# Four-layer graph attention network over 8192 nodes with bit-packed adjacency

A Trainium2 kernel in raw Bass, and a series of changes to it. Each change is traced through the code, then its result is given.

The kernel first streams the int32 adjacency in 16 pieces per group of 512 rows, turns each piece into 0/1 on the vector engine, and packs 16 rows into one uint16 word with matmuls into `pack_bank`, which the scalar engine copies to `bits`. Five sweeps over 16 groups then run the four layers, with two sweeps for layer 2. In a sweep the vector engine expands `bits` into `mask` chunk by chunk and forms `q` tiles in a ring of 8, and the tensor engine accumulates 64 tiles per group into one of two `acc` buffers. `outputs` and `new_rows` on the vector engine turn the previous group's `acc` into `xnew`, which the sync engine stores, while the scalar engine supplies exponentials, normalised rows and PSUM copies. Order between engines comes from explicit semaphores, and semaphore waits also stand between dependent instructions of the vector engine itself.

## The inputs

The reference program's inputs, by name, type and shape:

~~~text
x: float32 [8192, 128]
adj: int32 [8192, 8192]
L0_gnn_W: float32 [128, 128]
L0_gnn_a: float32 [256, 1]
L1_gnn_W: float32 [128, 128]
L1_gnn_a: float32 [256, 1]
L2_gnn_W: float32 [128, 128]
L2_gnn_a: float32 [256, 1]
L3_gnn_W: float32 [128, 128]
L3_gnn_a: float32 [256, 1]
~~~

## The kernel

This version passes the check below.

~~~python
from contextlib import ExitStack
import numpy as np
import concourse.bass as bass
from concourse import mybir
P = 128
F = 128
N = 8192
BLOCKS = 4
W = P * BLOCKS
GROUPS = N // W
KT = N // P
CHUNKS = 4
JC = KT // CHUNKS
WORDS = W // 16
RING = 8
AJ = 4
PIECES = KT // AJ
ADJ_RING = 4
VRING = 2
ONE = 0x4000
MASK_VALUE = 2.0
ALPHA = 0.2
EPS = 1e-5
THR = 1e-4
BIG = 2.0 ** 60
LN_SHIFT = 43
F32 = mybir.dt.float32
BF16 = mybir.dt.bfloat16
U16 = mybir.dt.uint16
I32 = mybir.dt.int32
ALU = mybir.AluOpType
ACT = mybir.ActivationFunctionType
AX = mybir.AxisListType
RMAX = bass.bass_isa.ReduceOp.max
SWEEPS = [(0, "full"), (1, "full"), (2, "count"), (2, "kept"), (3, "full")]
class Group:
    def __init__(self, half, parity):
        self.half, self.parity = half, parity
        self.value = half * 2 + parity
def every_group(eng, body, tail):
    body(Group(0, 0), None, True)
    with eng.Fori(0, GROUPS // 2 - 1) as p:
        body(Group(p, 1), Group(p, 0), True)
        body(Group(p + 1, 0), Group(p, 1), True)
    body(Group(GROUPS // 2 - 1, 1), Group(GROUPS // 2 - 1, 0), False)
    tail(Group(GROUPS // 2 - 1, 1))
class Chain:
    def __init__(self, eng, sem):
        self.eng, self.sem, self.base, self.n = eng, sem, 0, 0
    def at(self, base):
        self.base, self.n = base, 0
    def __call__(self, ins):
        self.n += 1
        ins.then_inc(self.sem, 1)
        self.eng.wait_ge(self.sem, self.base + self.n)
def build(nc, x, adj, ws, avs, out):
    x_rows = x.rearrange("(g q p) f -> g p q f", q=BLOCKS, p=P)
    out_rows = out.rearrange("(g q p) f -> g p q f", q=BLOCKS, p=P)
    xs = nc.dram_tensor("x_between_layers", (N, F), F32).ap()
    xs_rows = xs.rearrange("(g q p) f -> g p q f", q=BLOCKS, p=P)
    adj_pieces = adj.rearrange("(g q p) (k c) -> g k p q c", q=BLOCKS, p=P, c=AJ * P)
    with ExitStack() as ctx:
        def sb(name, shape, dt):
            return ctx.enter_context(nc.sbuf_tensor(name, shape, dt))
        def ps(name, shape):
            return ctx.enter_context(nc.psum_tensor(name, shape, F32))
        def sem(name):
            return ctx.enter_context(nc.semaphore(name))
        bits = sb("bits", [P, GROUPS, KT, WORDS], U16)
        vals = sb("vals", [P, KT, F + 1], F32)
        wh = sb("wh", [P, KT, F], F32)
        mask = sb("mask", [P, 2, JC, W], U16)
        q = sb("q", [P, RING, W], F32)
        rrow = sb("rrow", [P, 2, W], F32)
        taurow = sb("taurow", [P, 2, W], F32)
        keep = sb("keep", [P, VRING, 2, W], BF16)
        diag = sb("diag", [P, BLOCKS, P], F32)
        xin = sb("xin", [P, BLOCKS, F], F32)
        xnew = sb("xnew", [P, BLOCKS, F], F32)
        e = sb("e", [P, BLOCKS, F], F32)
        hT = sb("hT", [P, BLOCKS, F], F32)
        w_sb = sb("w_sb", [P, 4, F], F32)
        a_sb = sb("a_sb", [P, 4, 2], F32)
        wa = sb("wa", [P, 4, 2], F32)
        ident = sb("ident", [P, P], F32)
        ones = sb("ones", [P, P], F32)
        nth = sb("nth", [P, P], F32)
        packer = sb("packer", [P, BLOCKS, WORDS], BF16)
        mean = sb("mean", [P, F], F32)
        s = sb("s", [P, 2, KT], F32)
        smax = sb("smax", [P, 1], F32)
        S = sb("S", [P, 1], F32)
        shift = sb("shift", [P, 2], F32)
        R = sb("R", [P, KT], F32)
        D = sb("D", [P, KT], F32)
        r = sb("r", [P, KT], F32)
        tau = sb("tau", [P, KT], F32)
        t1 = sb("t1", [P, KT], F32)
        t2 = sb("t2", [P, KT], F32)
        sbig = sb("sbig", [P, KT], F32)
        valid = sb("valid", [P, KT], F32)
        validb = sb("validb", [P, KT], BF16)
        den = sb("den", [P, KT], F32)
        cnt = sb("cnt", [P, KT], F32)
        kappa = sb("kappa", [P, KT], F32)
        den4 = sb("den4", [P, BLOCKS], F32)
        none4 = sb("none4", [P, BLOCKS], F32)
        rec4 = sb("rec4", [P, BLOCKS], F32)
        stats = sb("stats", [P, BLOCKS, 6], F32)
        mean2 = sb("mean2", [P, BLOCKS], F32)
        ve = sb("ve", [P, BLOCKS], F32)
        sd = sb("sd", [P, BLOCKS], F32)
        rs = sb("rs", [P, BLOCKS], F32)
        rt = sb("rt", [P, BLOCKS], F32)
        nm = sb("nm", [P, BLOCKS], F32)
        acc = [ps(f"acc{k}", [P, 2, 512]) for k in range(2)]
        ps_bc = ps("ps_bc", [P, 512])
        ps_tr = ps("ps_tr", [P, 512])
        ps_wh = ps("ps_wh", [P, 512])
        ps_s = ps("ps_s", [P, 512])
        o, h, wT = xnew, e, hT
        adj_int = mask[:, :, :, :].rearrange("p a b c -> p (a b c)").bitcast(I32).rearrange(
            "p (n q c) -> p n q c", n=ADJ_RING, q=BLOCKS)
        adj_bf = q[:, :, :].rearrange("p a b -> p (a b)").bitcast(BF16).rearrange(
            "p (n q c) -> p n q c", n=ADJ_RING, q=BLOCKS)
        mask_bf = mask[:, :, :, :].rearrange("p a b c -> p (a b c)").bitcast(BF16).rearrange(
            "p (a b c) -> p a b c", a=2, b=JC)
        pack_bank = [acc[k // 2][:, k % 2, :] for k in range(4)]
        consts_ready = sem("consts_ready")
        weights_in = sem("weights_in")
        wT_done = sem("wT_done")
        wT_copied = sem("wT_copied")
        wa_done = sem("wa_done")
        wa_copied = sem("wa_copied")
        adj_in = [sem(f"adj_in{k}") for k in range(ADJ_RING)]
        adj_binary = sem("adj_binary")
        adj_packed = sem("adj_packed")
        bits_ready = sem("bits_ready")
        mask_ready = sem("mask_ready")
        q_ready = sem("q_ready")
        q_used = sem("q_used")
        acc_free = sem("acc_free")
        diag_ready = sem("diag_ready")
        row_done = sem("row_done")
        row_ready = sem("row_ready")
        keep_ready = sem("keep_ready")
        keep_used = sem("keep_used")
        mask_kept = sem("mask_kept")
        var_ready = [sem(f"var_ready{k}") for k in range(4)]
        sd_ready = [sem(f"sd_ready{k}") for k in range(4)]
        norm_ready = [sem(f"norm_ready{k}") for k in range(4)]
        h_ready = [sem(f"h_ready{k}") for k in range(4)]
        tr_done = [sem(f"tr_done{k}") for k in range(4)]
        hT_ready = [sem(f"hT_ready{k}") for k in range(4)]
        wh_done = [sem(f"wh_done{k}") for k in range(4)]
        wh_ready = [sem(f"wh_ready{k}") for k in range(4)]
        ln_chain = [sem(f"ln_chain{k}") for k in range(4)]
        out_chain = [sem(f"out_chain{k}") for k in range(5)]
        elu_arg = [sem(f"elu_arg{k}") for k in range(4)]
        elu_exp = [sem(f"elu_exp{k}") for k in range(4)]
        x_new = [sem(f"x_new{k}") for k in range(4)]
        x_in = [[sem(f"x_in{k}_{b}") for b in range(2)] for k in range(5)]
        x_out = [[sem(f"x_out{k}_{b}") for b in range(2)] for k in range(4)]
        smax_ready = sem("smax_ready")
        S_ready = sem("S_ready")
        mean_done = sem("mean_done")
        shift_ready = sem("shift_ready")
        exps_ready = sem("exps_ready")
        vals_ready = sem("vals_ready")
        edge_chain = sem("edge_chain")
        log_arg = sem("log_arg")
        log_ready = sem("log_ready")
        rows_of = [1, 1, 1, 2, 1]
        rows_before = [sum(rows_of[:k]) * GROUPS for k in range(5)]
        mean_index = {0: 0, 1: 1, 3: 2}
        CONSTS = 5 + 16
        block = ctx.enter_context(nc.Block())
        @block.sync
        def _(sp):
            for k in range(4):
                sp.dma_start(w_sb[:, k, :], ws[k]).then_inc(weights_in, 16)
                for c in range(2):
                    sp.dma_start(a_sb[:, k, c:c + 1], avs[k][c * F:(c + 1) * F, :]).then_inc(weights_in, 16)
            def load_rows(k, src, g):
                sp.dma_start(xin[:, :, :], src[g.value]).then_inc(x_in[k][g.parity], 16)
            def pieces(g):
                for k in range(PIECES):
                    if k == 3:
                        sp.wait_ge(h_ready[0], g.value)
                        load_rows(4, x_rows, g)
                    slot = k % ADJ_RING
                    sp.wait_ge(adj_binary, g.value * PIECES + (k + 1 - ADJ_RING))
                    sp.dma_start(adj_int[:, slot, :, :], adj_pieces[g.value, k]).then_inc(adj_in[slot], 16)
            def pieces_first():
                g = Group(0, 0)
                load_rows(4, x_rows, g)
                for k in range(PIECES):
                    slot = k % ADJ_RING
                    if k >= ADJ_RING:
                        sp.wait_ge(adj_binary, k + 1 - ADJ_RING)
                    sp.dma_start(adj_int[:, slot, :, :], adj_pieces[0, k]).then_inc(adj_in[slot], 16)
            pieces_first()
            pieces(Group(0, 1))
            with sp.Fori(1, GROUPS // 2) as p:
                pieces(Group(p, 0))
                pieces(Group(p, 1))
            for k in range(4):
                src = x_rows if k == 0 else xs_rows
                dst = out_rows if k == 3 else xs_rows
                if k == 0:
                    sp.wait_ge(h_ready[0], GROUPS)
                load_rows(k, src, Group(0, 0))
                def store(g, load_next):
                    sp.wait_ge(x_new[k], g.value + 1)
                    sp.dma_start(dst[g.value], xnew[:, :, :]).then_inc(x_out[k][g.parity], 16)
                    if load_next:
                        sp.wait_ge(x_out[k][g.parity], g.half * 16 + 16)
                        load_rows(k, src, Group(g.half + g.parity, 1 - g.parity))
                with sp.Fori(0, GROUPS // 2 - 1) as p:
                    store(Group(p, 0), True)
                    store(Group(p, 1), True)
                store(Group(GROUPS // 2 - 1, 0), True)
                store(Group(GROUPS // 2 - 1, 1), False)
                for b in range(2):
                    sp.wait_ge(x_out[k][b], 16 * (GROUPS // 2))
        @block.gpsimd
        def _(pool):
            nc.gpsimd.memset(ident[:, :], 0.0).then_inc(consts_ready, 1)
            nc.gpsimd.memset(packer[:, :, :], 0.0).then_inc(consts_ready, 1)
            nc.gpsimd.memset(ones[:, :], 1.0).then_inc(consts_ready, 1)
            nc.gpsimd.memset(nth[:, :], 1.0 / N).then_inc(consts_ready, 1)
            pool.wait_ge(consts_ready, 4)
            nc.gpsimd.affine_select(out=ident[:, :], in_=ident[:, :], compare_op=ALU.not_equal, fill=1.0,
                                    base=0, pattern=[[-1, P]], channel_multiplier=1).then_inc(consts_ready, 1)
            step = 5
            for b in range(BLOCKS):
                for m in range(4):
                    nc.gpsimd.affine_select(out=packer[:, b, :], in_=packer[:, b, :], compare_op=ALU.not_equal,
                                            fill=float(2 ** (4 * b + m)), base=-WORDS * m,
                                            pattern=[[-1, WORDS]], channel_multiplier=1).then_inc(consts_ready, 1)
                    step += 1
                    pool.wait_ge(consts_ready, step)
            for k in range(4):
                pool.wait_ge(smax_ready, k + 1)
                nc.gpsimd.partition_all_reduce(S[:, :], smax[:, :], P, RMAX).then_inc(S_ready, 1)
        @block.vector
        def _(dve):
            edge = Chain(dve, edge_chain)
            LN_STEPS = 9
            def stats_of(k, xt, g):
                ln = Chain(dve, ln_chain[k])
                ln.at(g.value * LN_STEPS)
                for b in range(BLOCKS):
                    last = nc.vector.bn_stats(stats[:, b, :], xt[:, b, :])
                ln(last)
                nc.vector.tensor_tensor(mean2[:, :], stats[:, :, 1], stats[:, :, 4], ALU.add)
                nc.vector.tensor_tensor(ve[:, :], stats[:, :, 2], stats[:, :, 5], ALU.add)
                ln(nc.vector.tensor_tensor(rt[:, :], stats[:, :, 1], stats[:, :, 4], ALU.subtract))
                ln(nc.vector.tensor_tensor(rt[:, :], rt[:, :], rt[:, :], ALU.mult))
                ln(nc.vector.scalar_tensor_tensor(ve[:, :], rt[:, :], F / 4.0, ve[:, :], ALU.mult, ALU.add))
                nc.vector.tensor_scalar(ve[:, :], ve[:, :], 1.0 / F, EPS, ALU.mult, ALU.add)\
                    .then_inc(var_ready[k], 1)
            def scales_of(k, g):
                ln = Chain(dve, ln_chain[k])
                ln.at(g.value * LN_STEPS + 4)
                dve.wait_ge(sd_ready[k], g.value + 1)
                ln(nc.vector.reciprocal(rs[:, :], sd[:, :]))
                ln(nc.vector.tensor_tensor(rt[:, :], rs[:, :], rs[:, :], ALU.mult))
                ln(nc.vector.tensor_tensor(rt[:, :], rt[:, :], ve[:, :], ALU.mult))
                ln(nc.vector.tensor_scalar(rt[:, :], rt[:, :], -0.5, 1.5, ALU.mult, ALU.add))
                ln(nc.vector.tensor_tensor(rs[:, :], rs[:, :], rt[:, :], ALU.mult))
                assert ln.n == LN_STEPS - 4
                nc.vector.scalar_tensor_tensor(nm[:, :], mean2[:, :], -0.5, rs[:, :], ALU.mult, ALU.mult)\
                    .then_inc(norm_ready[k], 1)
            dve.wait_ge(consts_ready, CONSTS)
            def binary(g, first):
                for k in range(PIECES):
                    slot = k % ADJ_RING
                    dve.wait_ge(adj_in[slot], (g.value * (PIECES // ADJ_RING) + (k // ADJ_RING + 1)) * 16)
                    if not first or k >= ADJ_RING:
                        dve.wait_ge(adj_packed, g.value * PIECES + (k + 1 - ADJ_RING))
                    nc.vector.tensor_scalar(adj_bf[:, slot, :, :], adj_int[:, slot, :, :], 0, None, ALU.is_gt)\
                        .then_inc(adj_binary, 1)
                    if k == 4:
                        dve.wait_ge(x_in[4][g.parity], g.half * 16 + 16)
                        stats_of(0, xin[:, :, :], g)
                    if k == 8:
                        scales_of(0, g)
            binary(Group(0, 0), True)
            binary(Group(0, 1), False)
            with dve.Fori(1, GROUPS // 2) as p:
                binary(Group(p, 0), False)
                binary(Group(p, 1), False)
            dve.wait_ge(adj_packed, GROUPS * PIECES)
            def diagonal(sw, g, n):
                if n < rows_of[sw]:
                    col = [r, tau][n]
                    before = rows_of[sw] * g.value + (rows_before[sw] + n)
                    if not isinstance(before, int) or before > 0:
                        dve.wait_ge(row_done, before)
                    for b in range(BLOCKS):
                        last = nc.vector.tensor_scalar(diag[:, b, :], ident[:, :],
                                                       col[:, bass.ds(g.value * BLOCKS + b, 1)], None, ALU.mult)
                    last.then_inc(diag_ready, 1)
            def start_of_layer(k):
                dve.wait_ge(wh_ready[k], GROUPS)
                nc.vector.tensor_reduce(smax[:, :], s[:, 1, :], AX.X, ALU.max).then_inc(smax_ready, 1)
                if k == 2:
                    edge(nc.vector.tensor_reduce(t1[:, :], wh[:, :, :], AX.X, ALU.add))
                    edge(nc.vector.tensor_scalar(valid[:, :], t1[:, :], 0.0, None, ALU.not_equal))
                    edge(nc.vector.tensor_copy(validb[:, :], valid[:, :]))
                    nc.vector.tensor_scalar(sbig[:, :], s[:, 1, :], BIG, None, ALU.mult)
                dve.wait_ge(S_ready, k + 1)
                first = nc.vector.tensor_scalar(shift[:, 0:1], S[:, :], ALPHA - 1.0, None, ALU.mult)
                if k == 0:
                    first.then_inc(acc_free, 1)
                nc.vector.tensor_scalar(shift[:, 1:2], S[:, :], -ALPHA, None, ALU.mult)
                nc.vector.tensor_scalar(t2[:, :], s[:, 0, :], S[:, 0:1], 0.0, ALU.add, ALU.max)\
                    .then_inc(shift_ready, 1)
                dve.wait_ge(exps_ready, k + 1)
                if k == 2:
                    edge(nc.vector.tensor_tensor(D[:, :], D[:, :], valid[:, :], ALU.mult))
                diagonal([0, 1, 2, 4][k], Group(0, 0), 0)
                nc.vector.tensor_copy(vals[:, :, F], D[:, :])
                for c in range(CHUNKS):
                    t = slice(c * JC, (c + 1) * JC)
                    nc.vector.tensor_tensor(vals[:, t, 0:F], wh[:, t, :],
                                            D[:, t].rearrange("p (t o) -> p t o", o=1).broadcast_to([P, JC, F]),
                                            ALU.mult).then_inc(vals_ready, 1)
                if k != 2:
                    dve.wait_ge(mean_done, mean_index[k] + 1)
                    edge(nc.vector.tensor_copy(mean[:, :], ps_s[:, 128:128 + F]))
            def thresholds():
                edge(nc.vector.tensor_scalar(t1[:, :], den[:, :], THR / MASK_VALUE * 2.0 ** LN_SHIFT,
                                             2.0 ** -60, ALU.mult, ALU.max))
                nc.vector.tensor_scalar(t2[:, :], s[:, 0, :], S[:, 0:1], None, ALU.add).then_inc(log_arg, 1)
                dve.wait_ge(log_ready, 1)
                edge(nc.vector.scalar_tensor_tensor(t2[:, :], t2[:, :], ALPHA, t2[:, :], ALU.mult, ALU.max))
                edge(nc.vector.scalar_tensor_tensor(t1[:, :], t1[:, :], -LN_SHIFT * float(np.log(2.0)), t2[:, :],
                                                    ALU.add, ALU.add))
                edge(nc.vector.scalar_tensor_tensor(t1[:, :], t1[:, :], 1.0 / ALPHA, t1[:, :], ALU.mult, ALU.min))
                edge(nc.vector.tensor_tensor(tau[:, :], t1[:, :], s[:, 0, :], ALU.subtract))
                edge(nc.vector.tensor_scalar(t1[:, :], den[:, :], 0.0, None, ALU.is_equal))
                edge(nc.vector.tensor_tensor(t1[:, :], t1[:, :], den[:, :], ALU.add))
                edge(nc.vector.reciprocal(t1[:, :], t1[:, :]))
                edge(nc.vector.scalar_tensor_tensor(kappa[:, :], cnt[:, :], 1.0 / MASK_VALUE, t1[:, :],
                                                    ALU.mult, ALU.mult))
            def column(t, i):
                return t[:, i:i + 1]
            def chunk(sw, g, c):
                kind = SWEEPS[sw][1]
                done = (g.value + sw * GROUPS) * KT + c * JC
                buf = c % 2
                if kind == "count":
                    if not isinstance(done, int) or done >= 2 * JC:
                        dve.wait_ge(q_used, done - JC)
                for b in range(16):
                    op, amount = (ALU.logical_shift_left, 14 - b) if b <= 14 else (ALU.logical_shift_right, 1)
                    last = nc.vector.tensor_scalar(
                        mask[:, buf, :, b * WORDS:(b + 1) * WORDS],
                        bits[:, g.value, c * JC:(c + 1) * JC, :], amount, ONE, op, ALU.bitwise_and)
                last.then_inc(mask_ready, 1)
                dve.wait_ge(mask_ready, (g.value + sw * GROUPS) * CHUNKS + (c + 1))
                for j in range(JC):
                    if kind == "kept" and j % 2 == 0:
                        t = g.value * (KT // 2) + (c * JC + j) // 2
                        dve.wait_ge(keep_ready, t + 1)
                        pair = mask_bf[:, buf, j:j + 2, :]
                        nc.vector.tensor_tensor(pair, pair, keep[:, ((c * JC + j) // 2) % VRING, :, :], ALU.min)\
                            .then_inc(mask_kept, 1)
                        dve.wait_ge(mask_kept, t + 1)
                    tile = done + j
                    if not isinstance(tile, int) or tile >= RING:
                        dve.wait_ge(q_used, tile + (1 - RING))
                    nc.vector.scalar_tensor_tensor(
                        q[:, j % RING, :], rrow[:, g.parity, :], column(R, c * JC + j), mask_bf[:, buf, j, :],
                        ALU.max, ALU.mult).then_inc(q_ready, 1)
            OUT_STEPS = {"full": 5, "count": 1, "kept": 2}
            def outputs(sw, g):
                k, kind = SWEEPS[sw]
                a = acc[g.parity]
                chain = Chain(dve, out_chain[sw])
                chain.at(g.value * OUT_STEPS[kind])
                dve.wait_ge(q_used, (g.value + (sw * GROUPS + 1)) * KT)
                cols = bass.ds(g.value * BLOCKS, BLOCKS)
                if kind == "count":
                    chain(nc.vector.tensor_copy(den[:, cols], a[:, 0, 0:BLOCKS]))
                    nc.vector.tensor_copy(cnt[:, cols], a[:, 0, BLOCKS:2 * BLOCKS]).then_inc(acc_free, 1)
                    dve.wait_ge(acc_free, g.value + (sw * GROUPS + 2))
                    return
                dve.wait_ge(x_in[k][g.parity], g.half * 16 + 16)
                num = a[:, :, 0:2 * (F + 1)].rearrange("p a (b f) -> p a b f", b=2)[:, :, :, 0:F]
                o4 = o[:, :, :].rearrange("p (a b) f -> p a b f", a=2)
                if kind == "full":
                    dens = a[:, :, F:2 * (F + 1):F + 1]
                    d22 = den4[:, :].rearrange("p (a b) -> p a b", a=2)
                    chain(nc.vector.tensor_copy(d22, dens))
                    chain(nc.vector.tensor_scalar(none4[:, :], den4[:, :], 0.0, None, ALU.is_equal))
                    chain(nc.vector.tensor_tensor(den4[:, :], den4[:, :], none4[:, :], ALU.add))
                    chain(nc.vector.reciprocal(rec4[:, :], den4[:, :]))
                    scale = rec4[:, :]
                else:
                    chain(nc.vector.tensor_copy(rec4[:, :], kappa[:, cols]))
                    scale = rec4[:, :]
                scale = scale.rearrange("p (a b o) -> p a b o", a=2, o=1).broadcast_to([P, 2, 2, F])
                ins = nc.vector.tensor_tensor(o4, num, scale, ALU.mult)
                ins.then_inc(acc_free, 1)
                dve.wait_ge(acc_free, g.value + (sw * GROUPS + 2))
                if kind == "full":
                    for b in range(BLOCKS):
                        last = nc.vector.scalar_tensor_tensor(o[:, b, :], mean[:, :], none4[:, b:b + 1], o[:, b, :],
                                                              ALU.mult, ALU.add)
                    chain(last)
                else:
                    chain(nc.vector.tensor_tensor(o[:, :, :], o[:, :, :], wh[:, cols, :], ALU.add))
                if k == 0:
                    nc.vector.tensor_tensor(xnew[:, :, :], xin[:, :, :], o[:, :, :], ALU.add)\
                        .then_inc(x_new[k], 1)
                else:
                    nc.vector.tensor_scalar(e[:, :, :], o[:, :, :], 0.0, None, ALU.min).then_inc(elu_arg[k], 1)
            def new_rows(sw, g):
                k, kind = SWEEPS[sw]
                if kind == "count":
                    return
                xn = xnew[:, :, :]
                if k > 0:
                    nc.vector.scalar_tensor_tensor(o[:, :, :], o[:, :, :], 0.0, xin[:, :, :],
                                                   ALU.max, ALU.add).then_inc(elu_arg[k], 1)
                    dve.wait_ge(elu_arg[k], g.value * 2 + 2)
                    dve.wait_ge(elu_exp[k], g.value + 1)
                    nc.vector.scalar_tensor_tensor(xn, e[:, :, :], -1.0, o[:, :, :], ALU.add, ALU.add)\
                        .then_inc(x_new[k], 1)
                dve.wait_ge(x_new[k], g.value + 1)
                if k < 3:
                    stats_of(k + 1, xn, g)
            def rows_scaled(sw, g):
                k, kind = SWEEPS[sw]
                if kind != "count" and k < 3:
                    scales_of(k + 1, g)
            def body(sw):
                def group(g, before, more):
                    n = rows_of[sw] * g.value + (rows_before[sw] + rows_of[sw])
                    dve.wait_ge(row_ready, n)
                    for c in range(CHUNKS):
                        chunk(sw, g, c)
                        if c == 0:
                            if before:
                                outputs(sw, before)
                            if more:
                                diagonal(sw, Group(g.half + g.parity, 1 - g.parity), 0)
                        if before and c == 1:
                            new_rows(sw, before)
                        if before and c == 2:
                            rows_scaled(sw, before)
                        if more and c == 2:
                            diagonal(sw, Group(g.half + g.parity, 1 - g.parity), 1)
                return group
            def last_tail(sw):
                def tail(g):
                    outputs(sw, g)
                    new_rows(sw, g)
                    rows_scaled(sw, g)
                return tail
            for sw, (k, kind) in enumerate(SWEEPS):
                if kind == "kept":
                    thresholds()
                    diagonal(sw, Group(0, 0), 0)
                    diagonal(sw, Group(0, 0), 1)
                else:
                    start_of_layer(k)
                every_group(dve, body(sw), last_tail(sw))
        @block.tensor
        def _(pe):
            def transposes(k, g):
                pe.wait_ge(h_ready[k], g.value + 1)
                for b in range(BLOCKS):
                    last = nc.tensor.transpose(ps_tr[:, b * P:(b + 1) * P], h[:, b, :], ident[:, :])
                last.then_inc(tr_done[k], 1)
            def project(k, g):
                pe.wait_ge(hT_ready[k], g.value + 1)
                for b in range(BLOCKS):
                    nc.tensor.matmul(ps_wh[:, b * F:(b + 1) * F], hT[:, b, :], w_sb[:, k, :], start=True, stop=True)
                for b in range(BLOCKS):
                    last = nc.tensor.matmul(ps_s[:, 2 * b:2 * b + 2], hT[:, b, :], wa[:, k, :],
                                            start=True, stop=True)
                last.then_inc(wh_done[k], 1)
            pe.wait_ge(weights_in, 16 * 12)
            pe.wait_ge(consts_ready, CONSTS)
            for k in range(4):
                last = nc.tensor.transpose(ps_tr[:, k * P:(k + 1) * P], w_sb[:, k, :], ident[:, :])
            last.then_inc(wT_done, 1)
            pe.wait_ge(wT_copied, 1)
            for k in range(4):
                last = nc.tensor.matmul(ps_s[:, 2 * k:2 * k + 2], wT[:, k, :], a_sb[:, k, :], start=True, stop=True)
            last.then_inc(wa_done, 1)
            pe.wait_ge(wa_copied, 1)
            def pack(g, first):
                for k in range(PIECES):
                    quarter, slot = k // 4, k % ADJ_RING
                    if not first and k % 4 == 0:
                        pe.wait_ge(bits_ready, g.value * 4 + (quarter - 3))
                    pe.wait_ge(adj_binary, g.value * PIECES + (k + 1))
                    for t in range(AJ):
                        at = ((k % 4) * AJ + t) * WORDS
                        for b in range(BLOCKS):
                            last = nc.tensor.matmul(pack_bank[quarter][:, at:at + WORDS],
                                                    adj_bf[:, slot, b, t * P:(t + 1) * P], packer[:, b, :],
                                                    start=(b == 0), stop=(b == BLOCKS - 1))
                    last.then_inc(adj_packed, 1)
                    if k == 12:
                        transposes(0, g)
                    if k == 14:
                        project(0, g)
            pack(Group(0, 0), True)
            pack(Group(0, 1), False)
            with pe.Fori(1, GROUPS // 2) as p:
                pack(Group(p, 0), False)
                pack(Group(p, 1), False)
            def spread(sw, g, n):
                if n < rows_of[sw]:
                    done = rows_of[sw] * g.value + (rows_before[sw] + n)
                    pe.wait_ge(diag_ready, done + 1)
                    if not isinstance(done, int) or done > 0:
                        pe.wait_ge(row_ready, done)
                    for b in range(BLOCKS):
                        last = nc.tensor.matmul(ps_bc[:, b * P:(b + 1) * P], ones[:, :], diag[:, b, :],
                                                start=True, stop=True)
                    last.then_inc(row_done, 1)
            def mean_row(k):
                pe.wait_ge(wh_ready[k], GROUPS)
                for t in range(KT):
                    last = nc.tensor.matmul(ps_s[:, 128:128 + F], nth[:, :], wh[:, t, :],
                                            start=(t == 0), stop=(t == KT - 1))
                last.then_inc(mean_done, 1)
            def sweep_chunk(sw, g, c, middle):
                kind = SWEEPS[sw][1]
                a = acc[g.parity]
                for j in range(JC):
                    t = c * JC + j
                    pe.wait_ge(q_ready, (g.value + sw * GROUPS) * KT + (t + 1))
                    for b in range(BLOCKS):
                        weights = q[:, j % RING, b * P:(b + 1) * P]
                        if kind == "count":
                            nc.tensor.matmul(a[:, 0, b:b + 1], weights, vals[:, t, F:F + 1],
                                             start=(t == 0 and b == 0), stop=(t == KT - 1),
                                             skip_group_check=True)
                            last = nc.tensor.matmul(a[:, 0, BLOCKS + b:BLOCKS + b + 1],
                                                    mask_bf[:, c % 2, j, b * P:(b + 1) * P], validb[:, t:t + 1],
                                                    start=False, stop=(t == KT - 1), skip_group_check=True)
                        else:
                            at = (b % 2) * (F + 1)
                            last = nc.tensor.matmul(a[:, b // 2, at:at + F + 1], weights, vals[:, t, :],
                                                    start=(t == 0 and b % 2 == 0), stop=(t == KT - 1),
                                                    skip_group_check=True)
                    last.then_inc(q_used, 1)
                    if j == JC // 2 - 1:
                        middle()
            def body(sw):
                k, kind = SWEEPS[sw]
                projects = kind != "count" and k < 3
                def group(g, before, more):
                    if not isinstance(g.value, int) or g.value + sw > 0:
                        pe.wait_ge(acc_free, g.value + sw * GROUPS)
                    for c in range(CHUNKS):
                        def middle():
                            if c == 3 and more:
                                spread(sw, Group(g.half + g.parity, 1 - g.parity), 1)
                            if c == 3 and before and projects:
                                transposes(k + 1, before)
                        sweep_chunk(sw, g, c, middle)
                        if c == 1 and more:
                            spread(sw, Group(g.half + g.parity, 1 - g.parity), 0)
                        if c == 3 and before and projects:
                            project(k + 1, before)
                return group
            def last_tail(sw):
                k, kind = SWEEPS[sw]
                def tail(g):
                    if kind != "count" and k < 3:
                        transposes(k + 1, g)
                        project(k + 1, g)
                return tail
            for sw, (k, kind) in enumerate(SWEEPS):
                spread(sw, Group(0, 0), 0)
                spread(sw, Group(0, 0), 1)
                if kind != "kept":
                    if k != 2:
                        mean_row(k)
                    pe.wait_ge(vals_ready, CHUNKS * (k + 1))
                every_group(pe, body(sw), last_tail(sw))
        @block.scalar
        def _(act):
            act.wait_ge(wT_done, 1)
            nc.scalar.activation(wT[:, :, :], ps_tr[:, :].rearrange("p (k f) -> p k f", k=4), ACT.Copy)\
                .then_inc(wT_copied, 1)
            act.wait_ge(wa_done, 1)
            nc.scalar.activation(wa[:, :, :], ps_s[:, 0:8].rearrange("p (k c) -> p k c", k=4), ACT.Copy)\
                .then_inc(wa_copied, 1)
            def deviations(k, g):
                act.wait_ge(var_ready[k], g.value + 1)
                nc.scalar.activation(sd[:, :], ve[:, :], ACT.Sqrt).then_inc(sd_ready[k], 1)
            def normalised(k, xt, g):
                act.wait_ge(norm_ready[k], g.value + 1)
                for b in range(BLOCKS):
                    last = nc.scalar.activation(h[:, b, :], xt[:, b, :], ACT.Relu, bias=nm[:, b:b + 1],
                                                scale=rs[:, b:b + 1])
                last.then_inc(h_ready[k], 1)
            def copy_hT(k, g):
                act.wait_ge(tr_done[k], g.value + 1)
                nc.scalar.activation(hT[:, :, :], ps_tr[:, :].rearrange("p (b f) -> p b f", b=BLOCKS), ACT.Copy)\
                    .then_inc(hT_ready[k], 1)
            def copy_wh(k, g):
                act.wait_ge(wh_done[k], g.value + 1)
                cols = bass.ds(g.value * BLOCKS, BLOCKS)
                nc.scalar.activation(wh[:, cols, :], ps_wh[:, :].rearrange("p (b f) -> p b f", b=BLOCKS), ACT.Copy)
                nc.scalar.activation(s[:, :, cols], ps_s[:, 0:2 * BLOCKS].rearrange("p (b c) -> p c b", c=2),
                                     ACT.Copy).then_inc(wh_ready[k], 1)
            def words(g):
                for quarter in range(4):
                    act.wait_ge(adj_packed, g.value * PIECES + 4 * (quarter + 1))
                    nc.scalar.activation(
                        bits[:, g.value, quarter * JC:(quarter + 1) * JC, :],
                        pack_bank[quarter].rearrange("p (t n) -> p t n", t=JC), ACT.Copy).then_inc(bits_ready, 1)
                    if quarter == 1:
                        deviations(0, g)
                        normalised(0, xin[:, :, :], g)
                    if quarter == 2:
                        copy_hT(0, g)
                copy_wh(0, g)
            with act.Fori(0, GROUPS // 2) as p:
                words(Group(p, 0))
                words(Group(p, 1))
            def copy_rows(sw, g, n):
                if n < rows_of[sw]:
                    row = [rrow, taurow][n]
                    act.wait_ge(row_done, rows_of[sw] * g.value + (rows_before[sw] + n + 1))
                    nc.scalar.activation(row[:, g.parity, :], ps_bc[:, :], ACT.Copy).then_inc(row_ready, 1)
            def elu_exp_of(k, g):
                act.wait_ge(elu_arg[k], g.value * 2 + 1)
                nc.scalar.activation(e[:, :, :], e[:, :, :], ACT.Exp).then_inc(elu_exp[k], 1)
            def keep_tile(g, t):
                n = g.value * (KT // 2) + t
                if not isinstance(n, int) or n >= VRING:
                    act.wait_ge(mask_kept, n + (1 - VRING))
                for j in range(2):
                    last = nc.scalar.activation(keep[:, t % VRING, j, :], taurow[:, g.parity, :], ACT.Relu,
                                                scale=-BIG, bias=sbig[:, 2 * t + j:2 * t + j + 1])
                last.then_inc(keep_ready, 1)
            def steps(sw, g, before, more):
                k, kind = SWEEPS[sw]
                todo = []
                if before and kind != "count" and k > 0:
                    todo.append((JC + 4, lambda: elu_exp_of(k, before)))
                if more:
                    todo.append((2 * JC + 4, lambda: copy_rows(sw, Group(g.half + g.parity, 1 - g.parity), 0)))
                if before and kind != "count" and k < 3:
                    xt = xnew[:, :, :]
                    todo.append((2 * JC + 8, lambda: deviations(k + 1, before)))
                    todo.append((3 * JC + 4, lambda: normalised(k + 1, xt, before)))
                if more:
                    todo.append((3 * JC + 12, lambda: copy_rows(sw, Group(g.half + g.parity, 1 - g.parity), 1)))
                if before and kind != "count" and k < 3:
                    todo.append((KT, lambda: copy_hT(k + 1, before)))
                    todo.append((KT, lambda: copy_wh(k + 1, before)))
                return todo
            def body(sw):
                kind = SWEEPS[sw][1]
                def group(g, before, more):
                    todo = steps(sw, g, before, more)
                    if kind == "kept":
                        act.wait_ge(row_ready, rows_of[sw] * g.value + (rows_before[sw] + 2))
                        for t in range(KT // 2):
                            while todo and todo[0][0] <= 2 * t:
                                todo.pop(0)[1]()
                            keep_tile(g, t)
                    for _, do in todo:
                        do()
                return group
            def last_tail(sw):
                k, kind = SWEEPS[sw]
                def tail(g):
                    if kind == "count":
                        return
                    if k > 0:
                        elu_exp_of(k, g)
                    if k < 3:
                        deviations(k + 1, g)
                        normalised(k + 1, xnew[:, :, :], g)
                        copy_hT(k + 1, g)
                        copy_wh(k + 1, g)
                return tail
            for sw, (k, kind) in enumerate(SWEEPS):
                if kind == "kept":
                    act.wait_ge(log_arg, 1)
                    nc.scalar.activation(t1[:, :], t1[:, :], ACT.Ln).then_inc(log_ready, 1)
                else:
                    act.wait_ge(shift_ready, k + 1)
                    nc.scalar.activation(R[:, :], s[:, 1, :], ACT.Exp, scale=1.0 - ALPHA, bias=shift[:, 0:1])
                    nc.scalar.activation(D[:, :], s[:, 1, :], ACT.Exp, scale=ALPHA, bias=shift[:, 1:2])
                    nc.scalar.activation(r[:, :], t2[:, :], ACT.Exp, scale=ALPHA - 1.0).then_inc(exps_ready, 1)
                copy_rows(sw, Group(0, 0), 0)
                copy_rows(sw, Group(0, 0), 1)
                every_group(act, body(sw), last_tail(sw))
_WS = [f"L{k}_gnn_W" for k in range(4)]
_AS = [f"L{k}_gnn_a" for k in range(4)]
def kernel(**inputs):
    import numpy as _np
    import concourse.bacc as _bacc
    from concourse import mybir as _mybir
    from concourse.bass_utils import run_bass_kernel_spmd as _run
    nc = _bacc.Bacc("TRN2", target_bir_lowering=False, num_devices=1)
    arrays, aps = {}, {}
    for name in ["x", "adj"] + _WS + _AS:
        a = _np.ascontiguousarray(inputs[name])
        arrays[f"in_{name}_dram"] = a
        aps[name] = nc.dram_tensor(f"in_{name}_dram", a.shape, _mybir.dt.from_np(a.dtype), kind="ExternalInput").ap()
    out = nc.dram_tensor("out_0_dram", (N, F), F32, kind="ExternalOutput").ap()
    build(nc, aps["x"], aps["adj"], [aps[n] for n in _WS], [aps[n] for n in _AS], out)
    r = _run(nc, [arrays], core_ids=[0])
    return r.results[0]["out_0_dram"]
~~~

## The check

Each version is built for the chip and then run in the instruction-level simulator with its race detector on. The run must end, and the outputs must be finite and agree with the reference within bounds. A version can fail by a data race (a PSUM bank conflict among them), a semaphore race, a deadlock, NaN or inf, wrong values, a read of memory that it has not written, or a refusal by the build. The simulator fills memory that was never written with NaN and refuses most reads of bytes that still belong to an earlier tile.

## Change 1, to the kernel above

~~~diff
--- before.py
+++ after.py
@@ -214,7 +214,6 @@
                     sp.wait_ge(x_new[k], g.value + 1)
                     sp.dma_start(dst[g.value], xnew[:, :, :]).then_inc(x_out[k][g.parity], 16)
                     if load_next:
-                        sp.wait_ge(x_out[k][g.parity], g.half * 16 + 16)
                         load_rows(k, src, Group(g.half + g.parity, 1 - g.parity))
                 with sp.Fori(0, GROUPS // 2 - 1) as p:
                     store(Group(p, 0), True)
~~~

The change removes the `x_out` wait that `store` in the sync block performed before calling `load_rows` for the next group. Two things are to be checked: whether each store DMA has finished reading `xnew` before `outputs` writes the next group into `o`, which is the same buffer, and whether all vector reads of `xin` for a group are complete before `load_rows` overwrites it.

`load_rows` for the next group now stands directly behind the store on the sync queue. `outputs` awaits `x_in[k][g.parity]` at `g.half * 16 + 16` before it writes `o`, so that load has fully completed. Store and load both span 128 partitions, hence all 16 SDMA engines. The Trainium skill, page "DMA: Bandwidth & Descriptors", states that within one queue of one engine a completed later descriptor means the earlier one has finished reading. With all 16 engines done with the load, every read of `xnew` by the store is over. Between layers, the waits for `16 * (GROUPS // 2)` = 128 on both `x_out` semaphores still precede the next layer's first load.

`store` awaits `x_new[k]` at `g.value + 1`. For k = 0 the instruction that raises it is itself the reader of `xin`. For k > 0 the reader of `xin` raises `elu_arg[k]`, and the vector engine awaits `g.value * 2 + 2` there before issuing the instruction that raises `x_new[k]`. All reads of `xin` end before the load begins.

Verdict: it passes the check.

Result: the version passed the check.

## Change 2, on top of change 1

~~~diff
--- before.py
+++ after.py
@@ -385,8 +385,9 @@
                 if kind == "count":
                     chain(nc.vector.tensor_copy(den[:, cols], a[:, 0, 0:BLOCKS]))
                     nc.vector.tensor_copy(cnt[:, cols], a[:, 0, BLOCKS:2 * BLOCKS]).then_inc(acc_free, 1)
-                    dve.wait_ge(acc_free, g.value + (sw * GROUPS + 2))
+                    dve.wait_ge(acc_free, g.value + (sw * GROUPS + 1))
                     return
+                wait_xnew_free(k, g)
                 dve.wait_ge(x_in[k][g.parity], g.half * 16 + 16)
                 num = a[:, :, 0:2 * (F + 1)].rearrange("p a (b f) -> p a b f", b=2)[:, :, :, 0:F]
                 o4 = o[:, :, :].rearrange("p (a b) f -> p a b f", a=2)
@@ -404,7 +405,7 @@
                 scale = scale.rearrange("p (a b o) -> p a b o", a=2, o=1).broadcast_to([P, 2, 2, F])
                 ins = nc.vector.tensor_tensor(o4, num, scale, ALU.mult)
                 ins.then_inc(acc_free, 1)
-                dve.wait_ge(acc_free, g.value + (sw * GROUPS + 2))
+                dve.wait_ge(acc_free, g.value + (sw * GROUPS + 1))
                 if kind == "full":
                     for b in range(BLOCKS):
                         last = nc.vector.scalar_tensor_tensor(o[:, b, :], mean[:, :], none4[:, b:b + 1], o[:, b, :],
@@ -417,6 +418,10 @@
                         .then_inc(x_new[k], 1)
                 else:
                     nc.vector.tensor_scalar(e[:, :, :], o[:, :, :], 0.0, None, ALU.min).then_inc(elu_arg[k], 1)
+            def wait_xnew_free(k, g):
+                if isinstance(g.value, int) and g.value == 0:
+                    return
+                dve.wait_ge(x_out[k][1 - g.parity], (g.half + g.parity) * 16)
             def new_rows(sw, g):
                 k, kind = SWEEPS[sw]
                 if kind == "count":
@@ -558,8 +563,9 @@
                 k, kind = SWEEPS[sw]
                 projects = kind != "count" and k < 3
                 def group(g, before, more):
-                    if not isinstance(g.value, int) or g.value + sw > 0:
-                        pe.wait_ge(acc_free, g.value + sw * GROUPS)
+                    n = g.value + (sw * GROUPS - 1)
+                    if not isinstance(n, int) or n > 0:
+                        pe.wait_ge(acc_free, n)
                     for c in range(CHUNKS):
                         def middle():
                             if c == 3 and more:
@@ -600,6 +606,8 @@
                 nc.scalar.activation(sd[:, :], ve[:, :], ACT.Sqrt).then_inc(sd_ready[k], 1)
             def normalised(k, xt, g):
                 act.wait_ge(norm_ready[k], g.value + 1)
+                if not isinstance(g.value, int) or g.value > 0:
+                    act.wait_ge(tr_done[k], g.value)
                 for b in range(BLOCKS):
                     last = nc.scalar.activation(h[:, b, :], xt[:, b, :], ACT.Relu, bias=nm[:, b:b + 1],
                                                 scale=rs[:, b:b + 1])
~~~

The change adds `wait_xnew_free` to `outputs`, lowers the `acc_free` thresholds on the vector and tensor engines by one, and adds a `tr_done` wait to `normalised`. Two things are to be checked: whether the multiply into `o` completes before the vector instructions that read `o`, and whether `outputs` finishes reading `acc[g.parity]` before the tensor engine starts a new group there.

`start_of_layer` raises `acc_free` once at `k == 0`, and `outputs` raises it once per group. Before the multiply of a group the count is therefore already `g.value + (sw * GROUPS + 1)`, exactly what the lowered wait asks. In sweep 0, group 0, it asks for 1, and `first` supplied that 1. The wait passes with the multiply in flight, and `nc.vector.scalar_tensor_tensor(o[:, b, :], mean[:, :], none4[:, b:b + 1], o[:, b, :],` reads `o`, the buffer `xnew`. The Trainium skill, page "VectorE: DVE Perf Modes", says the drain between vector instructions does not make such a read safe. `wait_xnew_free` stands ahead of the multiply and orders nothing after it.

For `acc`, the tensor engine's wait is one short of the increment two groups back. Those reads run after chunk 0 of the preceding group, or in a `tail` before it, though, and `chain(last)` or the next `mask_ready` wait completes behind them on a strict FIFO queue. Chunks 1 to 3 then feed the `q_ready` counts that the tensor engine needs. That buffer is ordered; the read of `xnew` is a race.

Verdict: it fails with a data race.

Result: the version failed with a data race.

~~~text
RaceCondition: Single-core race (core 0)
READ(xnew) without proper synchronization with prior op WRITE(xnew) which is DVE instruction #695, but this READ is only synchronized with DVE instructions through #694.
Prior Instruction I-1459 : DVE TensorTensor wait:S[out_chain0]>=R[DVE_tmp_1456] out=[dt.float32@xnew_set:[[512, 128], [1, 512]]] in=[dt.float32@acc0_set:[[1024, 128], [512, 2], [129, 2], [1, 128]], dt.float32@rec4_set:[[4, 128], [1, 4], [0, 128]]] op=AluOpType.mult  update:S[acc_free]++1
[cut]
~~~

## Change 3, to the kernel above

~~~diff
--- before.py
+++ after.py
@@ -559,8 +559,9 @@
                 k, kind = SWEEPS[sw]
                 projects = kind != "count" and k < 3
                 def group(g, before, more):
-                    if not isinstance(g.value, int) or g.value + sw > 0:
-                        pe.wait_ge(acc_free, g.value + sw * GROUPS)
+                    n = g.value + (sw * GROUPS - 1)
+                    if not isinstance(n, int) or n > 0:
+                        pe.wait_ge(acc_free, n)
                     for c in range(CHUNKS):
                         def middle():
                             if c == 3 and more:
~~~

The change lowers by one the `acc_free` count that the tensor engine awaits at the start of each group in a sweep. Two things are to be checked: whether `outputs` has finished reading `acc[g.parity]` before a matmul with `start` set writes that buffer again, and whether the scalar engine's reads of `pack_bank` are complete before the first sweep's matmuls write `acc`.

Let n be `g.value + sw * GROUPS`. `start_of_layer` raises `acc_free` once and `outputs` once per group, so the last reader of `acc[g.parity]`, group n - 2, takes the count to n. The tensor engine now awaits n - 1, which covers only group n - 3. The remaining order comes through `q_ready`. The vector engine runs `outputs` for group n - 2 after chunk 0 of group n - 1, or in the previous sweep's `tail`, and awaits that group's own increment there. Only then does it form tiles 16 to 63 of group n - 1. The tensor engine awaits `q_ready` up to n * 64 in finishing that group, so the reads are over when group n starts.

In the first sweep group 0 has no `acc_free` wait and group 1's now asks for 0. Before the first sweep, `mean_row(0)` makes the tensor engine await `wh_ready[0]` at 16. The sixteenth increment comes from `copy_wh` at the end of the last `words` call, and the `pack_bank` reads stand ahead of it on the scalar engine's strict FIFO queue. Both buffers are free when written.

Verdict: it passes the check.

Result: the version passed the check.

## Change 4, on top of change 3

~~~diff
--- before.py
+++ after.py
@@ -214,7 +214,6 @@
                     sp.wait_ge(x_new[k], g.value + 1)
                     sp.dma_start(dst[g.value], xnew[:, :, :]).then_inc(x_out[k][g.parity], 16)
                     if load_next:
-                        sp.wait_ge(x_out[k][g.parity], g.half * 16 + 16)
                         load_rows(k, src, Group(g.half + g.parity, 1 - g.parity))
                 with sp.Fori(0, GROUPS // 2 - 1) as p:
                     store(Group(p, 0), True)
@@ -311,9 +310,7 @@
                     edge(nc.vector.tensor_copy(validb[:, :], valid[:, :]))
                     nc.vector.tensor_scalar(sbig[:, :], s[:, 1, :], BIG, None, ALU.mult)
                 dve.wait_ge(S_ready, k + 1)
-                first = nc.vector.tensor_scalar(shift[:, 0:1], S[:, :], ALPHA - 1.0, None, ALU.mult)
-                if k == 0:
-                    first.then_inc(acc_free, 1)
+                nc.vector.tensor_scalar(shift[:, 0:1], S[:, :], ALPHA - 1.0, None, ALU.mult)
                 nc.vector.tensor_scalar(shift[:, 1:2], S[:, :], -ALPHA, None, ALU.mult)
                 nc.vector.tensor_scalar(t2[:, :], s[:, 0, :], S[:, 0:1], 0.0, ALU.add, ALU.max)\
                     .then_inc(shift_ready, 1)
@@ -386,8 +383,9 @@
                 if kind == "count":
                     chain(nc.vector.tensor_copy(den[:, cols], a[:, 0, 0:BLOCKS]))
                     nc.vector.tensor_copy(cnt[:, cols], a[:, 0, BLOCKS:2 * BLOCKS]).then_inc(acc_free, 1)
-                    dve.wait_ge(acc_free, g.value + (sw * GROUPS + 2))
+                    dve.wait_ge(acc_free, g.value + (sw * GROUPS + 1))
                     return
+                wait_xnew_free(k, g)
                 dve.wait_ge(x_in[k][g.parity], g.half * 16 + 16)
                 num = a[:, :, 0:2 * (F + 1)].rearrange("p a (b f) -> p a b f", b=2)[:, :, :, 0:F]
                 o4 = o[:, :, :].rearrange("p (a b) f -> p a b f", a=2)
@@ -405,7 +403,7 @@
                 scale = scale.rearrange("p (a b o) -> p a b o", a=2, o=1).broadcast_to([P, 2, 2, F])
                 ins = nc.vector.tensor_tensor(o4, num, scale, ALU.mult)
                 ins.then_inc(acc_free, 1)
-                dve.wait_ge(acc_free, g.value + (sw * GROUPS + 2))
+                dve.wait_ge(acc_free, g.value + (sw * GROUPS + 1))
                 if kind == "full":
                     for b in range(BLOCKS):
                         last = nc.vector.scalar_tensor_tensor(o[:, b, :], mean[:, :], none4[:, b:b + 1], o[:, b, :],
@@ -418,6 +416,10 @@
                         .then_inc(x_new[k], 1)
                 else:
                     nc.vector.tensor_scalar(e[:, :, :], o[:, :, :], 0.0, None, ALU.min).then_inc(elu_arg[k], 1)
+            def wait_xnew_free(k, g):
+                if isinstance(g.value, int) and g.value == 0:
+                    return
+                dve.wait_ge(x_out[k][1 - g.parity], (g.half + g.parity) * 16)
             def new_rows(sw, g):
                 k, kind = SWEEPS[sw]
                 if kind == "count":
~~~

The change drops the `x_out` wait in `store`, adds `wait_xnew_free` to `outputs`, removes the `acc_free` increment from `start_of_layer`, and lowers the vector engine's `acc_free` thresholds by one. Two things are to be checked: whether every `acc_free` wait matches the increments that remain, and whether the `x_out` counts in `wait_xnew_free` hold back writes to `o` until the previous store has read `xnew`.

`outputs` is now the only source of `acc_free`, one increment per group. With n = `g.value + sw * GROUPS`, group n brings it to n + 1, and both vector waits ask for `g.value + (sw * GROUPS + 1)`. The tensor engine awaits n - 1 before group n, the count that group n - 2, last reader of the same `acc`, produces. Groups 0 and 1 need none; `mean_row(0)` awaits `wh_ready[0]` at 16, behind the scalar engine's reads of `pack_bank`. No wait exceeds what is raised.

Each store adds 16 to `x_out`. An even group has `g.half` odd-parity stores before it and asks `x_out[k][1]` for 16 times that; an odd group asks `x_out[k][0]` for 16 * (`g.half` + 1). So the previous store has fully completed before `o` is written. That store needs only `x_new[k]`, raised earlier, so no circle forms. Group 0 of a layer is held by `x_in[k][0]`, whose load follows the previous layer's waits for 128. The load in `store` follows `x_new[k]`, raised after every read of `xin`.

Verdict: it passes the check.

Result: the version passed the check.

## Change 5, on top of change 4

~~~diff
--- before.py
+++ after.py
@@ -214,6 +214,7 @@
                     sp.wait_ge(x_new[k], g.value + 1)
                     sp.dma_start(dst[g.value], xnew[:, :, :]).then_inc(x_out[k][g.parity], 16)
                     if load_next:
+                        sp.wait_ge(x_out[k][g.parity], g.half * 16 + 16)
                         load_rows(k, src, Group(g.half + g.parity, 1 - g.parity))
                 with sp.Fori(0, GROUPS // 2 - 1) as p:
                     store(Group(p, 0), True)
@@ -310,7 +311,9 @@
                     edge(nc.vector.tensor_copy(validb[:, :], valid[:, :]))
                     nc.vector.tensor_scalar(sbig[:, :], s[:, 1, :], BIG, None, ALU.mult)
                 dve.wait_ge(S_ready, k + 1)
-                nc.vector.tensor_scalar(shift[:, 0:1], S[:, :], ALPHA - 1.0, None, ALU.mult)
+                first = nc.vector.tensor_scalar(shift[:, 0:1], S[:, :], ALPHA - 1.0, None, ALU.mult)
+                if k == 0:
+                    first.then_inc(acc_free, 1)
                 nc.vector.tensor_scalar(shift[:, 1:2], S[:, :], -ALPHA, None, ALU.mult)
                 nc.vector.tensor_scalar(t2[:, :], s[:, 0, :], S[:, 0:1], 0.0, ALU.add, ALU.max)\
                     .then_inc(shift_ready, 1)
@@ -403,7 +406,7 @@
                 scale = scale.rearrange("p (a b o) -> p a b o", a=2, o=1).broadcast_to([P, 2, 2, F])
                 ins = nc.vector.tensor_tensor(o4, num, scale, ALU.mult)
                 ins.then_inc(acc_free, 1)
-                dve.wait_ge(acc_free, g.value + (sw * GROUPS + 1))
+                dve.wait_ge(acc_free, g.value + (sw * GROUPS + 2))
                 if kind == "full":
                     for b in range(BLOCKS):
                         last = nc.vector.scalar_tensor_tensor(o[:, b, :], mean[:, :], none4[:, b:b + 1], o[:, b, :],
~~~

The change restores the `x_out` wait in `store`, the `acc_free` increment in `start_of_layer`, and the higher `acc_free` threshold after the multiply into `o`, leaving the count branch's threshold as it was. Two things are to be checked: whether the copy into `cnt` completes before `thresholds` reads it, and whether `outputs` finishes reading `acc[g.parity]` before the tensor engine rewrites it.

With the `first` increment back, `acc_free` already stands at `g.value + (sw * GROUPS + 1)` before the copy into `cnt`, so the count branch's wait does not hold for that copy. The reader of `cnt` is the `kappa` instruction in `thresholds`. Eight `edge` calls stand between them, each awaiting the completion of an instruction issued behind the copy, and the Trainium skill, page "PSUM — Partial Sum Buffer", gives VectorE a strict FIFO queue. The copy is complete when `kappa` is formed. The multiply's restored threshold equals its own increment, so `o` is ordered too.

With n = `g.value + sw * GROUPS`, group n - 2 brings `acc_free` to n and the tensor engine awaits n - 1, one short. The reads of group n - 2 run after chunk 0 of group n - 1, or in a `tail` before it. In the count sweep a `mask_ready` wait completes behind the copies before chunk 1 forms `q`, and after its `tail` the `edge` waits of `thresholds` do; elsewhere the multiply is awaited directly. The tensor engine awaits `q_ready` at n * 64 before group n, so `acc` is free.

Verdict: it passes the check.

Result: the version passed the check.

## Change 6, to the kernel above

~~~diff
--- before.py
+++ after.py
@@ -386,8 +386,9 @@
                 if kind == "count":
                     chain(nc.vector.tensor_copy(den[:, cols], a[:, 0, 0:BLOCKS]))
                     nc.vector.tensor_copy(cnt[:, cols], a[:, 0, BLOCKS:2 * BLOCKS]).then_inc(acc_free, 1)
-                    dve.wait_ge(acc_free, g.value + (sw * GROUPS + 2))
+                    dve.wait_ge(acc_free, g.value + (sw * GROUPS + 1))
                     return
+                wait_xnew_free(k, g)
                 dve.wait_ge(x_in[k][g.parity], g.half * 16 + 16)
                 num = a[:, :, 0:2 * (F + 1)].rearrange("p a (b f) -> p a b f", b=2)[:, :, :, 0:F]
                 o4 = o[:, :, :].rearrange("p (a b) f -> p a b f", a=2)
@@ -405,7 +406,7 @@
                 scale = scale.rearrange("p (a b o) -> p a b o", a=2, o=1).broadcast_to([P, 2, 2, F])
                 ins = nc.vector.tensor_tensor(o4, num, scale, ALU.mult)
                 ins.then_inc(acc_free, 1)
-                dve.wait_ge(acc_free, g.value + (sw * GROUPS + 2))
+                dve.wait_ge(acc_free, g.value + (sw * GROUPS + 1))
                 if kind == "full":
                     for b in range(BLOCKS):
                         last = nc.vector.scalar_tensor_tensor(o[:, b, :], mean[:, :], none4[:, b:b + 1], o[:, b, :],
@@ -418,6 +419,10 @@
                         .then_inc(x_new[k], 1)
                 else:
                     nc.vector.tensor_scalar(e[:, :, :], o[:, :, :], 0.0, None, ALU.min).then_inc(elu_arg[k], 1)
+            def wait_xnew_free(k, g):
+                if isinstance(g.value, int) and g.value == 0:
+                    return
+                dve.wait_ge(x_out[k][1 - g.parity], (g.half + g.parity) * 16)
             def new_rows(sw, g):
                 k, kind = SWEEPS[sw]
                 if kind == "count":
~~~

The change adds `wait_xnew_free` to `outputs` and lowers by one both `acc_free` thresholds that `outputs` awaits. Two things are to be checked: whether the `x_out` counts awaited in `wait_xnew_free` are reached for every group without blocking the sync engine's stores, and whether the multiply into `o` completes before the following vector instructions read `o`.

Each store adds 16 to `x_out[k]` of its parity. An even group asks the odd semaphore for `g.half` * 16 and an odd group asks the even one for (`g.half` + 1) * 16, exactly the stores before it; the last group asks for 128, from eight stores. The store of the previous group awaits `x_new[k]` at `g.value`, which `outputs` (k = 0) or `new_rows` (k > 0) raised earlier on the vector engine. The counts are reached and the sync engine is not blocked.

The multiply `ins` raises `acc_free` by one. `start_of_layer` raised it once at `k == 0` and every earlier group once, so ahead of the multiply it already equals `g.value + (sw * GROUPS + 1)`, the lowered threshold. In sweep 0, group 0, that is 1 against 1. The next vector instruction, `nc.vector.scalar_tensor_tensor(o[:, b, :], mean[:, :], none4[:, b:b + 1], o[:, b, :],`, reads `o`, an alias of `xnew`, while nothing on the vector engine has awaited the multiply's write. The lowered wait of the count branch lies in sweep 2, so this race on `xnew` is met first.

Verdict: it fails with a data race.

Result: the version failed with a data race.

~~~text
RaceCondition: Single-core race (core 0)
READ(xnew) without proper synchronization with prior op WRITE(xnew) which is DVE instruction #695, but this READ is only synchronized with DVE instructions through #694.
Prior Instruction I-1487 : DVE TensorTensor wait:S[out_chain0]>=R[DVE_tmp_1484] out=[dt.float32@xnew_set:[[512, 128], [1, 512]]] in=[dt.float32@acc0_set:[[1024, 128], [512, 2], [129, 2], [1, 128]], dt.float32@rec4_set:[[4, 128], [1, 4], [0, 128]]] op=AluOpType.mult  update:S[acc_free]++1
[cut]
~~~

## Change 7, to the kernel above

~~~diff
--- before.py
+++ after.py
@@ -405,7 +405,7 @@
                 scale = scale.rearrange("p (a b o) -> p a b o", a=2, o=1).broadcast_to([P, 2, 2, F])
                 ins = nc.vector.tensor_tensor(o4, num, scale, ALU.mult)
                 ins.then_inc(acc_free, 1)
-                dve.wait_ge(acc_free, g.value + (sw * GROUPS + 2))
+                dve.wait_ge(acc_free, g.value + (sw * GROUPS + 1))
                 if kind == "full":
                     for b in range(BLOCKS):
                         last = nc.vector.scalar_tensor_tensor(o[:, b, :], mean[:, :], none4[:, b:b + 1], o[:, b, :],
~~~

The change lowers by one the `acc_free` count that `outputs` awaits after the multiply of `num` by `scale` into `o`. Two things are to be checked: whether that multiply's writes to `o` are complete before the next vector instructions read `o`, and whether its reads of `acc[g.parity]` are complete before the tensor engine starts another group in that buffer.

`ins` writes `o`, which is the buffer `xnew`, and raises `acc_free`. One increment came from `first` in `start_of_layer` at `k == 0`, and one from each group before. After the multiply of a group the total is `g.value + (sw * GROUPS + 2)`; before it, the total is one less, and one less is what the new wait asks. In sweep 0, group 0, `first` alone satisfies it. The wait thus says nothing about `ins`. The last completion known to the engine is that of the reciprocal, through `chain`, ahead of the multiply. `nc.vector.scalar_tensor_tensor(o[:, b, :], mean[:, :], none4[:, b:b + 1], o[:, b, :],` then reads `o` behind an unawaited write, and issue order on one engine does not make that read safe.

The tensor engine's `pe.wait_ge(acc_free, g.value + sw * GROUPS)` is unchanged. The multiply two groups back (in the count sweep the copy into `cnt`), last reader of the same `acc`, is the increment that reaches this count, and it fires on completion. That buffer is protected, but the read of `xnew` in the first full sweep is a race.

Verdict: it fails with a data race.

Result: the version failed with a data race.

~~~text
RaceCondition: Single-core race (core 0)
READ(xnew) without proper synchronization with prior op WRITE(xnew) which is DVE instruction #695, but this READ is only synchronized with DVE instructions through #694.
Prior Instruction I-1486 : DVE TensorTensor wait:S[out_chain0]>=R[DVE_tmp_1483] out=[dt.float32@xnew_set:[[512, 128], [1, 512]]] in=[dt.float32@acc0_set:[[1024, 128], [512, 2], [129, 2], [1, 128]], dt.float32@rec4_set:[[4, 128], [1, 4], [0, 128]]] op=AluOpType.mult  update:S[acc_free]++1
[cut]
~~~
